# A change to a kernel

A Trainium2 kernel in raw Bass. Each change is traced through the code before it is run; then its result is given, and at the end why.

## The inputs

From the reference program:

~~~python
kernel_name = 'mk_prb_d1_jaxref_r8_9cd6d6'
~~~

The reference program's inputs, by name, type and shape:

~~~text
L0_attn_x: float32 [32, 256, 128]
L0_attn_W_x: float32 [256, 128]
L0_attn_b_x: float32 [256]
L0_attn_W_g: float32 [256, 128]
L0_attn_b_g: float32 [256]
L0_attn_conv_w: float32 [256, 1, 3]
L0_attn_conv_b: float32 [256]
L0_attn_A_raw: float32 [256, 16]
L0_attn_B_ssm: float32 [256, 16]
L0_attn_C_ssm: float32 [256, 16]
L0_attn_W_dt: float32 [256, 128]
L0_attn_b_dt: float32 [256]
L0_attn_W_out: float32 [128, 256]
L0_attn_b_out: float32 [128]
L0_attn_ln_g: float32 [128]
L0_attn_ln_b: float32 [128]
L0_ffn_W1: float32 [8, 128, 512]
L0_ffn_b1: float32 [8, 512]
L0_ffn_W2: float32 [8, 512, 128]
L0_ffn_b2: float32 [8, 128]
~~~

## The kernel

This version passes the check below. Parts that the changes do not touch are left out, as marked.

~~~python
from contextlib import ExitStack
import concourse.bass as bass
from concourse import mybir
ALU = mybir.AluOpType
ACT = mybir.ActivationFunctionType
AX_X = mybir.AxisListType.X
F32 = mybir.dt.float32
F32R = mybir.dt.float32r
BF16 = mybir.dt.bfloat16
I32 = mybir.dt.int32
U32 = mybir.dt.uint32
P = 128
Q = 32
NQ = P // Q
FT = 256
EPS = 1e-5
SOFT = 20.0
DT_MIN, DT_MAX = 0.001, 2.0
ROUND = 12582912.0
def ssm_moe_layer(nc, x, W_x, b_x, W_g, b_g, conv_w, conv_b, A_raw, B_ssm, C_ssm, W_dt, b_dt,
                  W_out, b_out, ln_g, ln_b, W1, b1, W2, b2, out):
    B, L, D = x.shape
    H, S = A_raw.shape
    E, _, DFF = W1.shape
    assert D == P and H % P == 0 and DFF % P == 0 and L % P == 0
    NTOK = B * L
    NT = NTOK // P
    HB = H // P
    KB = DFF // P
    NC = L // Q
    BC = B * NC
    CH = 512
    NCH = NTOK // CH
    TPC = CH // P
    NG = P // NQ
    NPAIR = HB * NG // 2
    PPB = NG // 2
    MAXT = (NTOK + E * (FT - 1)) // FT
    ROWS = (MAXT + 4) * FT
    PIECES = [0, NT // 8, NT // 2, NT]
    QT = len(PIECES) - 1
    NACT = [6, 12, 23]
    XT8 = NT // 8
    GB = 4
    NGATE = B // GB
    FH = FT // P
    CUT = [0, 4, 6, 8, 10, 12, 14, 16]
    NF = len(CUT) - 1
    NYP = 8
    NLOW = 3
    with ExitStack() as ctx:
        def sb(name, shape, dt=F32):
            return ctx.enter_context(nc.sbuf_tensor(name, shape, dt))
        def sem(name):
            return ctx.enter_context(nc.semaphore(name))
        xs_dram = nc.dram_tensor("sorted_tokens", [ROWS, D], F32).ap()
        ys_dram = nc.dram_tensor("sorted_outputs", [ROWS, D], F32).ap()
        zero_dram = nc.dram_tensor("zero_row", [1, NTOK // 2], F32).ap()
        xn_dram = nc.dram_tensor("normalised_tokens", [NTOK, D], F32).ap()
        RA = sb("RA", [P, NTOK])
        RB = sb("RB", [P, HB, NTOK])
        RC = sb("RC", [P, HB, NTOK])
        XN = RA[:, :].rearrange("p (t d) -> p t d", d=D)
        UT = [RA[:, :].rearrange("p (g c) -> p g c", g=NG), RC[:, 0, :].rearrange("p (g c) -> p g c", g=NG)]
        YT = [RC[:, 1, :], RA[:, :]]
        INTRA = RB[:, 0, 0:NTOK // 2].rearrange("p (g m) -> p g m", m=2 * Q)
        NGRP = HB * NG
        INJ = RB[:, 1, 0:NGRP * NQ * S].rearrange("p (g m) -> p g m", m=NQ * S)
        READ = RB[:, 1, NGRP * NQ * S:NGRP * NQ * S + NPAIR * P].rearrange("p (r m) -> p r m", m=P)
        RR = sb("RR", [P, 7 * CH], F32R)
        NSLOT = 4
        iot = sb("iot", [P, 2 + E])
        tile1, tile256, e64 = iot[:, 0:1], iot[:, 1:2], iot[:, 2:2 + E]
        need = sb("need", [P, 1], I32)
        needr = sb("needr", [1, MAXT + 4], I32)
        xh = [RR[:, s * CH:(s + 1) * CH] for s in range(2)]
        xl = [RR[:, (2 + s) * CH:(3 + s) * CH] for s in range(2)]
        PW = RR[:, 4 * CH:4 * CH + 2 * 3 * HB * P].rearrange("p (v j m) -> p v j m", v=2, m=P)
        W1h = [RR[:, o * DFF:(o + 1) * DFF] for o in (0, 1, 4)]
        W1l = [RR[:, o * DFF:(o + 1) * DFF] for o in (2, 3, 5)]
        XT = sb("XT", [P, 2 * FT], F32R)
        XTX = sb("XTX", [P, 4 * FT])
        XTF, XSIN = XTX[:, 0:2 * FT], XTX[:, 2 * FT:4 * FT]
        NTT = MAXT + 3
        TEXP = 26
        TZERO = 27
        assert TEXP < TZERO < NTOK // FT
        AR = sb("AR", [P, 11 * CH])
        ZERO = AR[:, 0:2 * CH]
        mb = [AR[:, (2 + s) * CH:(3 + s) * CH] for s in range(2)]
# ... lines 91 to 93 left out
        RAWX = sb("RAWX", [P, DFF])
        W1RAW = [AR[:, 3 * CH:4 * CH], AR[:, 9 * CH:10 * CH], AR[:, 10 * CH:11 * CH], RAWX[:, :]]
        def raw_slot(k):
            return k + 1 if k < 2 else 0 if k % 2 == 0 else 3
        def raw_loads(k):
            return sum(raw_slot(j) == raw_slot(k) for j in range(k + 1))
        HID = [AR[:, (4 + 2 * n) * CH:(6 + 2 * n) * CH].rearrange("p (k t) -> p k t", k=KB) for n in range(2)]
        YSB = AR[:, 8 * CH:9 * CH]
        TG = AR[:, 9 * CH:11 * CH]
        identity = sb("identity", [P, P])
        vrows = sb("vrows", [8 + E * KB, P])
        VC = sb("VC", [P, 8 + E * KB])
# ... lines 106 to 111 left out
        b2s = sb("b2s", [P, 3, D])
# ... lines 113 to 127 left out
        acc1 = sb("acc1", [P, HB, NCH])
# ... lines 129 to 131 left out
        dtv = sb("dtv", [P, HB, 2])
# ... lines 133 to 136 left out
        tsi = sb("tsi", [P, E], I32)
# ... lines 138 to 148 left out
        VG = (1, 3, 11, 12, 13, 15)
        def scaled(g):
            by_v = sum(v <= g for v in VG)
            return g + 1 - by_v, by_v
# ... lines 153 to 155 left out
        def carve(region, n, dt=F32):
            a = region[:, o[0]:o[0] + n]
            o[0] += n
            return a if dt == F32 else a.bitcast(dt)
        RC1 = RC[:, 1, :]
        WRAW = carve(RC1, (3 * HB + HB) * D).rearrange("p (j d) -> p j d", d=D)
        WT = carve(RC1, 3 * HB * P)
        WOP = carve(RC1, HB * P).rearrange("p (b h) -> p b h", b=HB)
        ST = carve(RC1, NT * 6).rearrange("p (t k) -> p t k", k=6)
# ... lines 165 to 167 left out
        OH = carve(RC1, E * NT // 2, BF16)
        PI = carve(RC1, E * NT)
        PA = carve(RC1, E * NT)
        ONE = carve(RC1, E * NT)
        NUL = carve(RC1, P // 2, BF16)
        ONEB = carve(RC1, P // 2, BF16)
# ... lines 174 to 179 left out
        EX = carve(RC1, NS2).rearrange("p (b s j) -> p b s j", b=HB, s=S)
        ER = carve(RC1, HB * S * Q).rearrange("p (b s j) -> p b s j", b=HB, s=S)
        KP = carve(RC1, HB * (2 * Q - 1)).rearrange("p (b j) -> p b j", b=HB)
        TA = carve(RC1, HB * (Q + 1) * Q)
        TB = carve(RC1, HB * (Q + 1) * Q)
        D0 = [AR[:, 0:2 * BC], RAWX[:, :]]
        SX = [AR[:, 2 * (n + 1) * BC:2 * (n + 2) * BC] for n in range(2)]
        NDUO = NPAIR // 2
        DPB = PPB // 2
        TB8 = 8
        NB8 = NT // TB8
        TC = TB8 * D
        def batch(region, k):
            return region[:, k * TC:(k + 1) * TC].rearrange("p (t d) -> p t d", d=D)
        NAR = NB8 // 2
        GA = [batch(AR[:, 3 * CH:], n) for n in range(NAR)] + [batch(RB[:, 0, NTOK // 2:], n) for n in range(NB8 - NAR)]
        TH = NTOK // 4
        VV = [batch(RB[:, 1, o4:], k) for o4 in (0, 2 * TH, TH, 3 * TH) for k in range(2)]
        assert NB8 == 8 and NG * P == NTOK // 2 and NG * NQ * S == NTOK // 4 and PPB * P == NTOK // 4
        PS = ctx.enter_context(nc.psum_tensor("PS", [P, 8, 512], F32))
        ps = [PS[:, n, :] for n in range(8)]
        XB = [batch(RC[:, 1, :], NB8 - NAR + n) for n in range(NAR - 1)] + [batch(XTX[:, :], 0)] + [batch(RB[:, 0, :], n) for n in range(NB8 - NAR)]
        def vpsum(t):
            return ps[(t // 4) % 8][:, (t % 4) * D:(t % 4 + 1) * D]
        def vv(t):
            return VV[t // TB8][:, t % TB8, :]
# ... lines 206 to 220 left out
        s_step2 = sem("sync_steps")
# ... lines 222 to 248 left out
        s_needr = sem("blocks_needed_in_a_row")
# ... lines 250 to 265 left out
        s_eexp = sem("decays_ready")
        s_jv = sem("iotas_ready")
        s_mat = sem("matrices_ready")
        s_zrow = sem("zero_row_stored")
        s_gdone = sem("gates_done")
        s_rzero = sem("reading_matrix_cleared")
        s_w1 = [sem(f"w1_loaded_{s}") for s in range(4)]
        s_w2 = [sem(f"w2_loaded_{s}") for s in range(3)]
        s_ws = sem("w1_split")
        s_b2 = sem("b2_pair_ready")
        s_xs = sem("sorted_tile_loaded")
        s_tt = sem("sorted_tile_transposed")
# ... lines 278 to 280 left out
        s_re = [sem(f"expert_{n}_relu") for n in "ab"]
        s_m2 = sem("expert_output_summed")
        s_ysb = sem("expert_output_in_sbuf")
        s_yad = sem("expert_bias_added")
        s_yst = sem("expert_output_stored")
# ... lines 286 to 304 left out
        ys_v = ys_dram.rearrange("(t h p) d -> t p h d", h=FH, p=P)
        xs_z = xs_dram.rearrange("(p r) d -> p (r d)", p=P)
        ZR = 2 * CH // D
        XSR = ROWS // P
        NZ = -(-XSR // ZR)
        YR = (ROWS - NTOK) // P
        NY = -(-YR // ZR)
# ... lines 312 to 321 left out
        NSMALL = len(small)
        def slot(i):
            return bass.ds((i & 1) * FT, FT)
        def tile_of(region, i):
            return region[:, slot(i)].rearrange("p (h d) -> p h d", h=FH)
        def gate_cols(n):
            return slice(n * GB * L, (n + 1) * GB * L)
        def expert_bounds(eng):
            eng.wait_ge(s_bnd, 1)
            return [0, *nc.values_load_multi_w_load_instructions(tsi[0:1, :], engines=(eng.engine,), min_val=1, max_val=MAXT)[1]]
        block = ctx.enter_context(nc.Block())
        @block.sync
        def _(sp):
# ... lines 335 to 337 left out
            for dst, src in small:
                sp.dma_start(dst, src, allow_slow_non_contiguous=True).then_inc(s_small, 16)
            sp.wait_ge(s_zero, 1)
            for n in range(NZ):
                w = min(ZR, XSR - n * ZR) * D
                sp.dma_start(xs_z[:, n * ZR * D:n * ZR * D + w], ZERO[:, 0:w]).then_inc(s_fill, 16)
            for n in range(NY):
                w = min(ZR, YR - n * ZR) * D
                sp.dma_start(ys_dram[NTOK:ROWS, :].rearrange("(p r) d -> p (r d)", p=P)[:, n * ZR * D:n * ZR * D + w],
                             ZERO[:, 0:w]).then_inc(s_fily, 16)
            sp.dma_start(zero_dram.rearrange("o (r c) -> (o r) c", c=2 * CH), ZERO[0:NTOK // (4 * CH), :]).then_inc(s_zrow, 16)
            for k in range(2):
                sp.dma_start(W1RAW[raw_slot(k)], W1[k]).then_inc(s_w1[raw_slot(k)], 16)
            sp.wait_ge(s_nrm, QT)
            sp.wait_ge(s_nra, QT)
            def store_xn(c):
                if c >= 2:
                    sp.wait_ge(s_xt[c % 2], c // 2)
                sp.dma_start(xn_v[:, c * TPC:(c + 1) * TPC, :], XN[:, c * TPC:(c + 1) * TPC, :]).then_inc(s_xnd, 16)
            def load_w1(k):
                sp.dma_start(W1RAW[raw_slot(k)], W1[k % E]).then_inc(s_w1[raw_slot(k)], 16)
            def load_w2(k):
                sp.dma_start(W2S[k % 3], W2[k % E].rearrange("(k p) d -> p k d", p=P)).then_inc(s_w2[k % 3], 16)
                sp.dma_start(b2s[:, k % 3, :], b2[k % E:k % E + 1, :].broadcast_to([P, D])).then_inc(s_w2[k % 3], 16)
            for c in range(6):
                store_xn(c)
            bounds = expert_bounds(sp)
            sp.wait_ge(s_need, 1)
            sp.dma_start(needr[:, :], need[0:MAXT + 4, 0:1], allow_slow_non_contiguous=True).then_inc(s_needr, 16)
            for c in range(6, 12):
                store_xn(c)
            sp.wait_ge(s_needr, 16)
            def wait_rows(i):
                sp.wait_ge(s_ready, sp.value_load(needr[0:1, i], min_val=1, max_val=NT))
            def load_tile(t):
                for q in range(NQ):
                    part = xs_v[q][t] if isinstance(t, int) else xs_v[q][bass.ds(t, 1)].rearrange("o b k a -> b (o k) a")
                    sp.dma_start(XSIN[Q * q:Q * q + Q, slot(t)].rearrange("p (k a) -> p k a", a=Q), part).then_inc(s_xs, 16)
            wait_rows(slice(0, 1))
            load_tile(0)
            sp.wait_ge(s_fill, 16 * NZ)
            sp.wait_ge(s_fily, 16 * NY)
            sp.wait_ge(s_zrow, 16)
            for s in range(2):
                load_w2(s)
            wait_rows(slice(1, 2))
            sp.wait_ge(s_xs, 16 * NQ)
            load_tile(1)
            for c in range(12, NCH):
                store_xn(c)
            sp.wait_ge(s_tt, 1)
            wait_rows(slice(2, 3))
            sp.wait_ge(s_xs, 2 * 16 * NQ)
            load_tile(2)
            for hb in range(HB):
# ... lines 393 to 396 left out
            load_w2(2)
            sp.wait_ge(s_tt, 2)
            wait_rows(slice(3, 4))
            sp.wait_ge(s_xs, 3 * 16 * NQ)
            load_tile(3)
            for g in range(E):
                if 1 <= g < E - 1:
                    sp.wait_ge(s_m2, bounds[g])
                    load_w2(g + 2)
                if 1 <= g <= E - 3:
                    if g == 1:
                        sp.wait_ge(s_ws, 3)
                    else:
                        sp.wait_ge(s_wps, g - 1)
                    load_w1(g + 3)
                with sp.Fori(bounds[g], bounds[g + 1]) as i:
                    sp.wait_ge(s_xs, i * (16 * NQ) + 4 * 16 * NQ)
                    sp.sem_inc(s_step2, 1)
                    sp.wait_ge(s_tt, i + 3)
                    sp.sem_inc(s_step2, 1)
                    wait_rows(bass.ds(i + 4, 1))
                    sp.sem_inc(s_step2, 1)
                    load_tile(i + 4)
                    sp.wait_ge(s_yad, i + 1)
                    sp.sem_inc(s_step2, 1)
                    sp.wait_ge(s_yst, i * 16 + 32)
                    sp.sem_inc(s_step2, 1)
                    sp.dma_start(ys_v[bass.ds(i, 1)].rearrange("o p h d -> p (o h) d"), tile_of(YSB, i)).then_inc(s_yst, 16)
            def load_x(n):
                sp.dma_start(XB[n], x_v[:, n * TB8:(n + 1) * TB8, :]).then_inc(s_xg[n], 16)
            def load_xn(n):
                sp.dma_start(VV[n], xn_v[:, n * TB8:(n + 1) * TB8, :]).then_inc(s_xr[n], 16)
            sp.wait_ge(s_xs, bounds[E] * (16 * NQ) + 4 * 16 * NQ)
            sp.sem_inc(s_step2, 1)
            sp.wait_ge(s_tt, bounds[E] + 3)
            sp.sem_inc(s_xs, 16 * NQ * (NTT - NTOK // FT - 4))
            sp.wait_ge(s_m2, bounds[E])
            sp.sem_inc(s_step2, 1)
            sp.wait_ge(s_yst, bounds[E] * 16 + 32)
            sp.sem_inc(s_step2, 1)
            sp.wait_ge(s_mat, 1)
            for n in range(NAR - 1):
                load_x(n)
            sp.wait_ge(s_tt, NTT)
            load_x(NAR - 1)
            sp.wait_ge(s_yps, PPB)
# ... lines 443 to 460 left out
        def _(pool):
            nc.gpsimd.memset(ZERO, 0.0).then_inc(s_zero, 1)
            nc.gpsimd.iota(jv[:, :], [[1, Q + 1]], base=0, channel_multiplier=0,
                           allow_small_or_imprecise_dtypes=True).then_inc(s_jv, 1)
            nc.gpsimd.iota(jr[:, :], [[-1, Q]], base=Q - 1, channel_multiplier=0,
                           allow_small_or_imprecise_dtypes=True).then_inc(s_jv, 1)
# ... lines 467 to 497 left out
            def prepare(g):
                pool.wait_ge(s_w2[g % 3], 32 * (g // 3 + 1))
                pool.wait_ge(s_w2[(g + 1) % 3], 32 * ((g + 1) // 3 + 1))
                if g >= 1:
                    pool.wait_ge(s_yad, bounds[g])
                nc.gpsimd.tensor_tensor(b2p[:, :], b2s[:, g % 3, :], b2s[:, (g + 1) % 3, :], ALU.add).then_inc(s_b2, 1)
                pool.wait_ge(s_b2, 3 * g + 1)
                nc.gpsimd.tensor_scalar(b2p[:, :], b2p[:, :], 0.5, 0.0, ALU.mult, ALU.add).then_inc(s_b2, 1)
                pool.wait_ge(s_b2, 3 * g + 2)
                pool.wait_ge(s_small, 16 * NSMALL)
                nc.gpsimd.tensor_tensor(b2p[:, :], b2p[:, :], lnb[:, :], ALU.add).then_inc(s_b2, 1)
                pool.wait_ge(s_b2, 3 * g + 3)
            bounds = expert_bounds(pool)
            pool.wait_ge(s_pos, 1)
            pool.wait_ge(s_fill, 16 * NZ)
            for t in range(NT + NSLOT):
# ... lines 514 to 525 left out
            def low_part(i):
                pool.wait_ge(s_xtr, i + 1)
                nc.gpsimd.tensor_tensor(XT[:, FT:2 * FT], XTF[:, slot(i)], XT[:, 0:FT].bitcast(F32), ALU.subtract
                                        ).then_inc(s_xlo, 1)
            for g in range(E):
# ... lines 531 to 534 left out
                                            ).then_inc(s_wps, 1)
                if g >= 1:
                    prepare(g)
                with pool.Fori(bounds[g], bounds[g + 1]) as i:
                    pool.wait_ge(s_ysb, i + 2)
                    nc.gpsimd.tensor_tensor(tile_of(YSB, i), tile_of(YSB, i), b2p[:, :].rearrange("p (o d) -> p o d", o=1).broadcast_to([P, FH, D]),
                                            ALU.add).then_inc(s_yad, 1)
                    with pool.If(i >= NLOW - 2):
                        with pool.If(i < bounds[E] - 1):
                            low_part(i + 2)
            pool.wait_ge(s_m2, bounds[E])
            pool.sem_inc(s_step, 1)
            pool.wait_ge(s_tt, bounds[E] + 3)
            pool.sem_inc(s_xlo, NTT - NTOK // FT)
            pool.wait_ge(s_yst, bounds[E] * 16 + 32)
            pool.sem_inc(s_step, 1)
            pool.wait_ge(s_mat, 1)
            early = 6 * NPAIR // 5
# ... lines 553 to 564 left out
        def _(act):
# ... lines 566 to 571 left out
            def quarter(q):
                act.wait_ge(s_lnv, q + 1)
                c = slice(PIECES[q], PIECES[q + 1])
                nc.scalar.activation(lt[5][:, c], lt[1][:, c], ACT.Ln, bias=epst).then_inc(s_act, 1)
                act.wait_ge(s_act, q + 1)
                nc.scalar.activation(rstd[:, c], lt[5][:, c], ACT.Exp, scale=-0.5).then_inc(s_lny, 1)
            def high(s, i):
                act.wait_ge(s_xt[s], i + 1)
                if not isinstance(i, int) or i:
                    act.wait_ge(s_pr[2][HB - 1], i * 2 + (s - 1))
                nc.scalar.activation(xh[s], ps[s], ACT.Copy, accum_out=sumx[:, bass.ds(i * 2 + s, 1)]).then_inc(s_hi[s], 1)
            def normalise(q):
                act.wait_ge(s_nmr, q + 1)
                for t in range(PIECES[q + 1] - NACT[q], PIECES[q + 1]):
                    if t == NT - 12:
                        high(0, 0)
                        high(1, 0)
                    ins = nc.scalar.activation(XN[:, t, :], XN[:, t, :], ACT.Identity, scale=rstd[:, t:t + 1],
                                               bias=nmr[:, t:t + 1])
                ins.then_inc(s_nra, 1)
            def weights():
                act.wait_ge(s_wt, 4 * HB)
                PWH = PW[:, 0, :, :].rearrange("p j m -> p (j m)")
                for b, n in ((0, 4 * P), (1, 2 * P)):
                    w = slice(b * 4 * P, b * 4 * P + n)
                    nc.scalar.activation(WT[:, w], ps[b][:, 0:n], ACT.Copy).then_inc(s_wr, 1)
                    nc.scalar.activation(PWH[:, w], ps[b][:, 0:n], ACT.Copy).then_inc(s_wh, 1)
                nc.scalar.activation(WoT[:, :, :].rearrange("p b d -> p (b d)"), ps[3][:, 2 * P:4 * P], ACT.Copy).then_inc(s_wo, 1)
            for q in range(QT):
                quarter(q)
                if q == QT - 1:
                    act.wait_ge(s_vt, 1)
                    nc.scalar.activation(VC[:, :], ps[2][:, 0:8 + E * KB], ACT.Copy).then_inc(s_vc, 1)
                normalise(q)
                if q == QT - 2:
                    weights()
            def gate_input(c):
                for hb in range(HB):
                    act.wait_ge(s_pr[2][hb], c + 1)
                    nc.scalar.activation(RC[:, hb, bass.ds(c * CH, CH)], ps[6 + hb], ACT.Identity,
                                         bias=bg[:, hb:hb + 1]).then_inc(s_ge[hb], 1)
            def softplus(c, blocks=range(HB)):
                for hb in blocks:
                    act.wait_ge(s_min[hb], c + 1)
                    nc.scalar.activation(eb[hb], mb[hb], ACT.Exp).then_inc(s_exp[hb], 1)
                    act.wait_ge(s_exp[hb], c + 1)
                    nc.scalar.activation(eb[hb], eb[hb], ACT.Ln, bias=1.0, accum_out=acc1[:, hb, bass.ds(c, 1)]
                                         ).then_inc(s_ln[hb], 1)
            act.wait_ge(s_vc, 1)
            bounds = expert_bounds(act)
            act.wait_ge(s_pos, 1)
            softplus(0)
            high(0, 1)
# ... lines 625 to 639 left out
            def high_weights(k):
                act.wait_ge(s_w1[raw_slot(k)], 16)
                nc.scalar.activation(W1h[k], W1RAW[raw_slot(k)], ACT.Copy).then_inc(s_wsh, 1)
            high_weights(0)
            act.wait_ge(s_tt, 1)
            nc.scalar.activation(XT[:, 0:FT], XTF[:, 0:FT], ACT.Copy).then_inc(s_xtr, 1)
            softplus(NCH - 1)
            act.wait_ge(s_pr[2][HB - 1], NCH)
            high_weights(1)
            gate_input(NCH - 1)
            NPIECE = HB * NGATE
            RCF = RC[:, :, :].rearrange("p b t -> p (b t)")
            def gate_piece(n):
                z = RCF[:, bass.ds(n * (GB * L), GB * L)]
                nc.scalar.activation(z, z, ACT.Tanh, scale=0.5).then_inc(s_sig, 1)
            def place_tile(i):
                act.wait_ge(s_tt, i + 1)
                act.wait_ge(s_xlo, i)
                nc.scalar.activation(XT[:, 0:FT], XTF[:, slot(i)], ACT.Copy).then_inc(s_xtr, 1)
            def hidden(g, i):
                for n in range(2):
                    e = (g + n) % E
                    for k in range(KB):
                        if k % 2 == 0:
                            act.wait_ge(s_m1[n], i * KB + (k + 2))
                        nc.scalar.activation(HID[n][:, k, :], ps[2 * n + k // 2][:, (k % 2) * FT:(k % 2 + 1) * FT],
                                             ACT.Relu, bias=B1C[:, e, k:k + 1]).then_inc(s_re[n], 1)
            def output(i):
                act.wait_ge(s_m2, i + 1)
                act.wait_ge(s_yst, i * 16 + 16)
                for h in range(FH):
                    ins = nc.scalar.activation(YSB[:, bass.ds((i & 1) * FT + h * D, D)], ps[5 + h][:, 0:D], ACT.Copy, scale=0.5)
                ins.then_inc(s_ysb, 1)
# ... lines 673 to 681 left out
            def expert_tile(g, i):
                hidden(g, i)
                place_tile(i + 1)
                if g < 2:
                    with act.If(i < NPIECE):
                        gate_piece(nc.s_assert_within(i, 0, NPIECE - 1, skip_runtime_bounds_check_because="the If"))
                with act.If(i == TEXP):
                    act.wait_ge(s_earg, 1)
                    nc.scalar.activation(EX, EX, ACT.Exp).then_inc(s_eexp, 1)
                    nc.scalar.activation(ER, ER, ACT.Exp).then_inc(s_eexp, 1)
                with act.If(i == TZERO):
                    act.wait_ge(s_gdone, 1)
                    act.wait_ge(s_zrow, 16)
                    act.dma_start(RB[:, 1, NTOK // 2:NTOK], zero_dram.broadcast_to([P, NTOK // 2])).then_inc(s_rzero, 16)
                output(i)
            for g in range(E):
                if g == 2:
# ... lines 699 to 701 left out
                if 1 <= g < E - 1:
                    k = g + 2
                    act.wait_ge(s_m2, bounds[g])
                    act.wait_ge(s_w1[raw_slot(k)], 16 * raw_loads(k))
                    nc.scalar.activation(W1h[k % 3], W1RAW[raw_slot(k)], ACT.Copy).then_inc(s_wph, 1)
# ... lines 707 to 713 left out
            def decay(q):
                if q >= 2:
                    act.wait_ge(s_scan, q - 1)
                for k in range(2):
                    r = 2 * q + k
                    nc.scalar.activation(D0[q % 2][:, k * BC:(k + 1) * BC], cmask[:, :], ACT.Identity,
                                         scale=A32[:, r:r + 1]).then_inc(s_d0, 1)
# ... lines 721 to 731 left out
            def scale_groups(k):
                act.wait_ge(s_fr, k + 1)
                for g in range(CUT[k], CUT[k + 1]):
                    if g in VG:
                        continue
                    for t in range(4 * g, 4 * g + 4):
                        j = t - 4 * CUT[k]
                        ins = nc.scalar.activation(vv(t), vpsum(t), ACT.Copy, scale=fs[k % 3][3][:, j:j + 1])
                    ins.then_inc(s_fn, 1)
# ... lines 741 to 758 left out
        def _(dve):
            count = [0]
            def link(ins):
                count[0] += 1
                ins.then_inc(s_dve, 1)
                dve.wait_ge(s_dve, count[0])
            V = nc.vector
# ... lines 766 to 776 left out
            def refine(v, y, a, b_):
                link(V.tensor_tensor(a, y, y, ALU.mult))
                link(V.tensor_tensor(b_, a, v, ALU.mult))
                link(V.tensor_scalar(a, b_, -0.5, 1.5, ALU.mult, ALU.add))
                link(V.tensor_tensor(y, y, a, ALU.mult))
            def variance(st, m, v, t1, t2):
                V.tensor_tensor(m, st[:, :, 1], st[:, :, 4], ALU.add)
                V.tensor_tensor(t1, st[:, :, 1], st[:, :, 4], ALU.subtract)
                link(V.tensor_tensor(v, st[:, :, 2], st[:, :, 5], ALU.add))
                link(V.scalar_tensor_tensor(t2, t1, 0.25, t1, ALU.mult, ALU.mult))
                V.tensor_scalar(m, m, 0.5, None, ALU.mult)
                link(V.scalar_tensor_tensor(t1, v, 1.0 / D, t2, ALU.mult, ALU.add))
# ... lines 789 to 805 left out
            def scales(q):
                c = slice(PIECES[q], PIECES[q + 1])
                link(V.tensor_tensor(xd[:, c, :], XN[:, c, 0:2], mean[:, c].rearrange("p (t o) -> p t o", o=1).broadcast_to(
                    [P, PIECES[q + 1] - PIECES[q], 2]), ALU.subtract))
                dve.wait_ge(s_lny, q + 1)
                y, a, b_ = rstd[:, c], lt[7][:, c], lt[8][:, c]
                link(V.tensor_tensor(a, y, y, ALU.mult))
                link(V.scalar_tensor_tensor(b_, lt[1][:, c], EPS, a, ALU.add, ALU.mult))
                link(V.tensor_scalar(a, b_, -0.5, 1.5, ALU.mult, ALU.add))
                link(V.tensor_tensor(y, y, a, ALU.mult))
                V.scalar_tensor_tensor(nmr[:, c], mean[:, c], -1.0, rstd[:, c], ALU.mult, ALU.mult).then_inc(s_nmr, 1)
# ... lines 817 to 836 left out
            def low(s, i):
                dve.wait_ge(s_hi[s], i + 1)
                V.tensor_tensor(xl[s], ps[s], xh[s].bitcast(F32), ALU.subtract).then_inc(s_lo[s], 1)
# ... lines 840 to 860 left out
            def clamp(c, hb):
                dve.wait_ge(s_pr[0][hb], c + 1)
                if not isinstance(c, int) or c:
                    dve.wait_ge(s_exp[hb], c)
                V.scalar_tensor_tensor(mb[hb], ps[2 + hb], bdt[:, hb:hb + 1], softc.broadcast_to([P, CH]), ALU.add, ALU.min,
                                       accum_out=acc2[:, hb, bass.ds(c, 1)]).then_inc(s_min[hb], 1)
            def split_low(k):
                dve.wait_ge(s_wsh, k + 1)
                V.tensor_tensor(W1l[k % 3], W1RAW[raw_slot(k)], W1h[k % 3].bitcast(F32), ALU.subtract).then_inc(s_ws, 1)
            def low_tile(i):
                dve.wait_ge(s_xtr, i + 1)
                V.tensor_tensor(XT[:, FT:2 * FT], XTF[:, slot(i)], XT[:, 0:FT].bitcast(F32), ALU.subtract
                                ).then_inc(s_xlo, 1)
            done = [0]
            def tiles_to(n):
                for i in range(done[0], min(n, NTT)):
                    dve.wait_ge(s_xs, 16 * NQ * (i + 1))
                    if i >= 2:
                        dve.wait_ge(s_xlo, i - 1)
                        dve.wait_ge(s_tt, i - 1)
                    V.transpose(XTF[:, slot(i)].rearrange("p (k b) -> p k b", b=Q),
                                XSIN[:, slot(i)].rearrange("p (k a) -> p k a", a=Q)).then_inc(s_tt, 1)
                    done[0] = i + 1
# ... lines 884 to 935 left out
            def ahead(j):
                return (10 * j + 64) // 20
            def split_weights(k):
                dve.wait_ge(s_w1[raw_slot(k)], 16 * raw_loads(k))
                V.tensor_copy(W1h[k % 3], W1RAW[raw_slot(k)]).then_inc(s_wsh, 1)
                split_low(k)
# ... lines 942 to 975 left out
                dve.wait_ge(s_min[hb], NCH)
                dve.wait_ge(s_ln[hb], NCH)
            dve.wait_ge(s_sumr, 1)
            V.tensor_reduce(dtv[:, :, 0], acc1[:, :, :], AX_X, ALU.add).then_inc(s_gdone, 1)
            link(V.tensor_reduce(dtv[:, :, 1], acc2[:, :, :], AX_X, ALU.add))
            link(V.tensor_tensor(dtv[:, :, 1], bdtm[:, :], dtv[:, :, 1], ALU.subtract))
            link(V.tensor_tensor(dtv[:, :, 0], dtv[:, :, 0], dtv[:, :, 1], ALU.add))
# ... lines 983 to 1016 left out
            link(V.tensor_reduce(quad[:, :], identity[:, :].rearrange("p (q i) -> p q i", q=NQ), AX_X, ALU.add))
            link(V.tensor_tensor(odd[:, :], quad[:, 0:2], quad[:, 2:4], ALU.add))
            tiles_to(29)
            dve.wait_ge(s_eexp, 1)
            V.tensor_scalar(sv[:, :, :], EX[:, :, :, 1], -1.0, None, ALU.add)
            link(V.tensor_scalar(sv2[:, :, :], Aneg[:, :, :], 1e-6, None, ALU.add))
            link(V.reciprocal(sv2[:, :, :], sv2[:, :, :]))
# ... lines 1024 to 1026 left out
            KT = TA[:, 0:HB * Q * S].rearrange("p (b j s) -> p b j s", b=HB, s=S)
# ... lines 1028 to 1034 left out
            TO = TA[:, 0:HB * Q * Q].rearrange("p (b i j) -> p b i j", b=HB, j=Q)
            TT = TB[:, 0:HB * Q * Q].rearrange("p (b g i) -> p b g i", b=HB, i=Q)
# ... lines 1037 to 1045 left out
            IE = TA[:, 0:HB * S * Q].rearrange("p (b s j) -> p b s j", b=HB, s=S)
            IT = TB[:, 0:HB * S * Q].rearrange("p (b g s) -> p b g s", b=HB, s=S)
# ... lines 1048 to 1061 left out
            RD = TA.rearrange("p (b i x) -> p b i x", b=HB, x=Q)
# ... lines 1063 to 1072 left out
                                  RD[:, hb])
            link(ins)
            tiles_to(35)
            dve.wait_ge(s_rzero, 16)
            RT = TB.rearrange("p (r a i) -> p a r i", a=2, i=Q + 1)
            for ab in range(2):
                for q in range(NQ):
# ... lines 1080 to 1085 left out
                    tiles_to(36)
            link(ins)
            link(V.tensor_tensor(A32[:, :], AP2[:, 0, :], AP2[:, 1, :], ALU.add))
            bounds = expert_bounds(dve)
            tiles_to(MAXT)
            dve.wait_ge(s_re[0], bounds[E] * KB)
            for n in range(2):
                ins = V.memset(ps[n][:, :].rearrange("p (b c) -> p b c", c=NC)[:, :, 0], 0.0)
            ins.then_inc(s_mat, 1)
            tiles_to(MAXT + 1)
            def y_piece(hb, n):
                if n == 0:
                    dve.wait_ge(s_yev, (hb + 1) * PPB)
                if hb == 0 and NB8 - NAR <= n < NB8 - 1:
                    dve.wait_ge(s_xb, n - (NB8 - NAR) + 1)
                w = BC // NYP
                V.transpose(YT[hb][:, n * w * Q:(n + 1) * w * Q].rearrange("p (c i) -> p c i", i=Q),
                            UT[hb][:, :, n * w:(n + 1) * w].rearrange("p g c -> p c g")).then_inc(s_ytr, 1)
            def add_x(n):
                dve.wait_ge(s_gat[n], 16 * TB8)
                dve.wait_ge(s_xg[n], 16)
                V.tensor_tensor(GA[n], GA[n], XB[n], ALU.add).then_inc(s_xb, 1)
            XQ = (DPB - 3, DPB + 1, DPB + 4)
            dve.wait_ge(s_m2, bounds[E])
            for q in range(NDUO):
                if q >= 2:
                    dve.wait_ge(s_yps, 2 * q - 2)
# ... lines 1113 to 1124 left out
            def scale_batch(k):
                w = 4 * (CUT[k + 1] - CUT[k])
                sq, a, _, y, b_ = (f[:, 0:w] for f in fs[k % 3])
                dve.wait_ge(s_fy, k + 1)
                link(V.tensor_tensor(a, y, y, ALU.mult))
                link(V.scalar_tensor_tensor(b_, sq, EPS * D, a, ALU.add, ALU.mult))
                link(V.scalar_tensor_tensor(a, b_, -0.5 / D, c15.broadcast_to([P, w]), ALU.mult, ALU.add))
                V.tensor_tensor(y, y, a, ALU.mult).then_inc(s_fr, 1)
            def scale_gain(g):
                k = max(j for j in range(NF) if CUT[j] <= g)
                dve.wait_ge(s_fr, k + 1)
                for t in range(4 * g, 4 * g + 4):
                    j = t - 4 * CUT[k]
                    ins = V.scalar_tensor_tensor(vv(t), vpsum(t), fs[k % 3][3][:, j:j + 1], lng[:, :], ALU.mult, ALU.mult)
                ins.then_inc(s_fp, 1)
            def by_scalar(n):
                return [g for g in (2 * n, 2 * n + 1) if g not in VG]
            def gain(n):
                w = 4 * len(by_scalar(n))
                dve.wait_ge(s_fn, scaled(by_scalar(n)[-1])[0])
                part = VV[n][:, 0:w, :]
                V.tensor_tensor(part, part, lng[:, :].rearrange("p (o d) -> p o d", o=1).broadcast_to([P, w, D]), ALU.mult
                                ).then_inc(s_fg, 1)
            def add_base(n):
                dve.wait_ge(s_fg, sum(len(by_scalar(m)) > 0 for m in range(n + 1)))
                dve.wait_ge(s_fp, scaled(2 * n + 1)[1])
                dve.wait_ge(s_xb, n + 1)
                V.tensor_tensor(VV[n], VV[n], GA[n], ALU.add).then_inc(s_fo, 1)
# ... lines 1153 to 1190 left out
            for h in (1, 0):
# ... lines 1192 to 1195 left out
                else:
                    gain(n)
                    dve.wait_ge(s_fg, sum(len(by_scalar(m)) > 0 for m in range(n + 1)))
                V.tensor_tensor(part, part, GA[n][:, 4 * h:4 * h + 4, :], ALU.add).then_inc(s_fo, 1)
        @block.tensor
        def _(pe):
            T = nc.tensor
# ... lines 1203 to 1211 left out
            R = 8 + E * KB
            T.transpose(ps[2][:, 0:R], vrows[:, :], identity[0:R, 0:R]).then_inc(s_vt, 1)
            def transpose_chunk(s, i):
                t0 = (i * 2 + s) * TPC
                q = sum(t0 >= b for b in PIECES[1:])
                pe.wait_ge(s_nrm, q + 1)
                pe.wait_ge(s_nra, q + 1)
                if i:
                    pe.wait_ge(s_lo[s], i)
                for t in range(TPC):
                    ins = T.transpose(ps[s][:, t * P:(t + 1) * P], XN[:, t0 + t, :], identity[:, :])
                ins.then_inc(s_xt[s], 1)
# ... lines 1224 to 1226 left out
            pe.wait_ge(s_oh, 1)
            T.matmul(ps[6], NUL, OH, start=True, stop=True).then_inc(s_rank, 1)
            T.matmul(ps[7], ONEB, OH, start=True, stop=True).then_inc(s_rank, 1)
            def project(s, i, parts=range(3)):
                c = i * 2 + s
                pe.wait_ge(s_lo[s], i + 1)
                for j in parts:
                    free = (s_min, s_ue, s_ge)[j]
                    for hb in range(HB):
                        if not isinstance(c, int) or c:
                            pe.wait_ge(free[hb], c)
                        n, bank = j * HB + hb, ps[2 + 2 * j + hb]
                        T.matmul(bank, PW[:, 0, n, :], xh[s], start=True, stop=False)
                        T.matmul(bank, PW[:, 0, n, :], xl[s], start=False, stop=False)
                        T.matmul(bank, PW[:, 1, n, :], xh[s], start=False, stop=True).then_inc(s_pr[j][hb], 1)
            pe.wait_ge(s_wl, 1)
            pe.wait_ge(s_wo, 1)
            pe.wait_ge(s_vc, 1)
            project(0, 0, [0, 1])
            pe.wait_ge(s_rkd, 1)
            project(0, 0, [2])
            transpose_chunk(0, 1)
            project(1, 0, [0, 1])
            bounds = expert_bounds(pe)
            project(1, 0, [2])
            for i in range(1, NCH // 2 - 1):
                transpose_chunk(1, i)
                project(0, i)
                transpose_chunk(0, i + 1)
                project(1, i)
            i = NCH // 2 - 1
# ... lines 1258 to 1268 left out
            for g in range(E):
# ... lines 1270 to 1273 left out
                with pe.Fori(bounds[g], bounds[g + 1]) as i:
                    pe.wait_ge(s_xlo, i + 1)
                    for n in range(2):
# ... lines 1277 to 1281 left out
                        for k in range(KB):
# ... lines 1283 to 1285 left out
                            T.matmul(bank, W1h[slot][:, w], XT[:, FT:2 * FT], start=False, stop=False)
                            T.matmul(bank, W1l[slot][:, w], XT[:, 0:FT], start=False, stop=True).then_inc(s_m1[n], 1)
                    if g == 0:
                        pe.wait_ge(s_ue[1], NCH)
# ... lines 1290 to 1316 left out
            def out_bank(r, w):
                return ps[2 + 2 * (r % 3) + w][:, 0:BC]
# ... lines 1319 to 1344 left out
            def first_half(n):
                pe.wait_ge(s_ytr, n * NYP // (NT // 4) + 1)
                pe.wait_ge(s_xr[n // 2], 16)
                if n >= 8:
                    pe.wait_ge(s_fn, scaled(n - 8)[0])
                    pe.wait_ge(s_fp, scaled(n - 8)[1])
                T.matmul(ps[n % 8].rearrange("p (t d) -> p t d", d=D), first[:, :],
                         bop[:, :].rearrange("p (o d) -> p o d", o=1).broadcast_to([P, 4, D]), start=True, stop=False)
                T.matmul(ps[n % 8], identity[:, :], VV[n // 2][:, 4 * (n % 2):4 * (n % 2) + 4, :].rearrange("p t d -> p (t d)"),
                         start=False, stop=False)
                for t in range(4 * n, 4 * n + 4):
                    T.matmul(vpsum(t), YT[0][:, t * P:(t + 1) * P], WoT[:, 0, :], start=False, stop=False)
            def second_half(n):
                pe.wait_ge(s_ytr, NYP + n * NYP // (NT // 4) + 1)
                for t in range(4 * n, 4 * n + 4):
                    ins = T.matmul(vpsum(t), YT[1][:, t * P:(t + 1) * P], WoT[:, 1, :], start=False, stop=(t % 4 == 3))
                ins.then_inc(s_po, 1)
# ... lines 1362 to 1368 left out
_INS = ['x', 'W_x', 'b_x', 'W_g', 'b_g', 'conv_w', 'conv_b', 'A_raw', 'B_ssm', 'C_ssm', 'W_dt', 'b_dt', 'W_out', 'b_out',
        'ln_g', 'ln_b']
_INS = ['L0_attn_' + n for n in _INS] + ['L0_ffn_' + n for n in ('W1', 'b1', 'W2', 'b2')]
_OUTS = [((32, 256, 128), 'float32')]
def kernel(**inputs):
# ... lines 1374 to 1379 left out
    for name in _INS:
        a = _np.ascontiguousarray(inputs[name])
        arrays[f"in_{name}_dram"] = a
        args.append(nc.dram_tensor(f"in_{name}_dram", a.shape, _mybir.dt.from_np(a.dtype), kind="ExternalInput").ap())
    for i, (shape, dtype) in enumerate(_OUTS):
        dt = _mybir.dt.from_np(_np.dtype(dtype))
        args.append(nc.dram_tensor(f"out_{i}_dram", shape, dt, kind="ExternalOutput").ap())
# ... lines 1387 to 1391 left out
~~~

## The check

Each version is built for the chip and then run in the instruction-level simulator with its race detector on. The run must end, and the outputs must be finite and agree with the reference within bounds. A version can fail by a data race, a semaphore race, a deadlock, NaN or inf, wrong values, a read of memory that it has not written, or a refusal by the build. The simulator fills memory that was never written with NaN and refuses most reads of bytes that still belong to an earlier tile.

## Change 1, to the kernel above

~~~diff
--- before.py
+++ after.py
@@ -36,7 +36,7 @@
     NPAIR = HB * NG // 2
     PPB = NG // 2
     MAXT = (NTOK + E * (FT - 1)) // FT
-    ROWS = (MAXT + 4) * FT
+    ROWS = (MAXT + 3) * FT
     PIECES = [0, NT // 8, NT // 2, NT]
     QT = len(PIECES) - 1
     NACT = [6, 12, 23]
@@ -55,7 +55,6 @@
             return ctx.enter_context(nc.semaphore(name))
         xs_dram = nc.dram_tensor("sorted_tokens", [ROWS, D], F32).ap()
         ys_dram = nc.dram_tensor("sorted_outputs", [ROWS, D], F32).ap()
-        zero_dram = nc.dram_tensor("zero_row", [1, NTOK // 2], F32).ap()
         xn_dram = nc.dram_tensor("normalised_tokens", [NTOK, D], F32).ap()
         RA = sb("RA", [P, NTOK])
         RB = sb("RB", [P, HB, NTOK])
@@ -72,7 +71,7 @@
         iot = sb("iot", [P, 2 + E])
         tile1, tile256, e64 = iot[:, 0:1], iot[:, 1:2], iot[:, 2:2 + E]
         need = sb("need", [P, 1], I32)
-        needr = sb("needr", [1, MAXT + 4], I32)
+        needr = sb("needr", [1, MAXT + 3], I32)
         xh = [RR[:, s * CH:(s + 1) * CH] for s in range(2)]
         xl = [RR[:, (2 + s) * CH:(3 + s) * CH] for s in range(2)]
         PW = RR[:, 4 * CH:4 * CH + 2 * 3 * HB * P].rearrange("p (v j m) -> p v j m", v=2, m=P)
@@ -83,8 +82,7 @@
         XTF, XSIN = XTX[:, 0:2 * FT], XTX[:, 2 * FT:4 * FT]
         NTT = MAXT + 3
         TEXP = 26
-        TZERO = 27
-        assert TEXP < TZERO < NTOK // FT
+        assert TEXP < NTOK // FT
         AR = sb("AR", [P, 11 * CH])
         ZERO = AR[:, 0:2 * CH]
         mb = [AR[:, (2 + s) * CH:(3 + s) * CH] for s in range(2)]
@@ -266,9 +264,6 @@
         s_eexp = sem("decays_ready")
         s_jv = sem("iotas_ready")
         s_mat = sem("matrices_ready")
-        s_zrow = sem("zero_row_stored")
-        s_gdone = sem("gates_done")
-        s_rzero = sem("reading_matrix_cleared")
         s_w1 = [sem(f"w1_loaded_{s}") for s in range(4)]
         s_w2 = [sem(f"w2_loaded_{s}") for s in range(3)]
         s_ws = sem("w1_split")
@@ -326,9 +321,10 @@
             return region[:, slot(i)].rearrange("p (h d) -> p h d", h=FH)
         def gate_cols(n):
             return slice(n * GB * L, (n + 1) * GB * L)
-        def expert_bounds(eng):
+        def expert_bounds(eng, groups=range(1, E + 1)):
             eng.wait_ge(s_bnd, 1)
-            return [0, *nc.values_load_multi_w_load_instructions(tsi[0:1, :], engines=(eng.engine,), min_val=1, max_val=MAXT)[1]]
+            c = slice(groups[0] - 1, groups[-1])
+            return [*nc.values_load_multi_w_load_instructions(tsi[0:1, c], engines=(eng.engine,), min_val=1, max_val=MAXT)[1]]
         block = ctx.enter_context(nc.Block())
         @block.sync
         def _(sp):
@@ -345,7 +341,6 @@
                 w = min(ZR, YR - n * ZR) * D
                 sp.dma_start(ys_dram[NTOK:ROWS, :].rearrange("(p r) d -> p (r d)", p=P)[:, n * ZR * D:n * ZR * D + w],
                              ZERO[:, 0:w]).then_inc(s_fily, 16)
-            sp.dma_start(zero_dram.rearrange("o (r c) -> (o r) c", c=2 * CH), ZERO[0:NTOK // (4 * CH), :]).then_inc(s_zrow, 16)
             for k in range(2):
                 sp.dma_start(W1RAW[raw_slot(k)], W1[k]).then_inc(s_w1[raw_slot(k)], 16)
             sp.wait_ge(s_nrm, QT)
@@ -361,9 +356,9 @@
                 sp.dma_start(b2s[:, k % 3, :], b2[k % E:k % E + 1, :].broadcast_to([P, D])).then_inc(s_w2[k % 3], 16)
             for c in range(6):
                 store_xn(c)
-            bounds = expert_bounds(sp)
+            bounds = [0, *expert_bounds(sp)]
             sp.wait_ge(s_need, 1)
-            sp.dma_start(needr[:, :], need[0:MAXT + 4, 0:1], allow_slow_non_contiguous=True).then_inc(s_needr, 16)
+            sp.dma_start(needr[:, :], need[0:MAXT + 3, 0:1], allow_slow_non_contiguous=True).then_inc(s_needr, 16)
             for c in range(6, 12):
                 store_xn(c)
             sp.wait_ge(s_needr, 16)
@@ -377,7 +372,6 @@
             load_tile(0)
             sp.wait_ge(s_fill, 16 * NZ)
             sp.wait_ge(s_fily, 16 * NY)
-            sp.wait_ge(s_zrow, 16)
             for s in range(2):
                 load_w2(s)
             wait_rows(slice(1, 2))
@@ -399,37 +393,52 @@
             wait_rows(slice(3, 4))
             sp.wait_ge(s_xs, 3 * 16 * NQ)
             load_tile(3)
+            sp.wait_ge(s_tt, 3)
+            wait_rows(slice(4, 5))
+            sp.wait_ge(s_xs, 4 * 16 * NQ)
+            load_tile(4)
+            def store_tile(i):
+                sp.wait_ge(s_yad, i + 1)
+                sp.sem_inc(s_step2, 1)
+                sp.wait_ge(s_yst, i * 16 + 32)
+                sp.sem_inc(s_step2, 1)
+                sp.dma_start(ys_v[bass.ds(i, 1)].rearrange("o p h d -> p (o h) d"), tile_of(YSB, i)).then_inc(s_yst, 16)
+            def expert_tile(i):
+                store_tile(i - 1)
+                with sp.If(i >= 2):
+                    sp.wait_ge(s_xs, i * (16 * NQ) + 3 * 16 * NQ)
+                    sp.sem_inc(s_step2, 1)
+                    sp.wait_ge(s_tt, i + 2)
+                    sp.sem_inc(s_step2, 1)
+                    wait_rows(bass.ds(i + 3, 1))
+                    sp.sem_inc(s_step2, 1)
+                    load_tile(i + 3)
             for g in range(E):
-                if 1 <= g < E - 1:
-                    sp.wait_ge(s_m2, bounds[g])
-                    load_w2(g + 2)
                 if 1 <= g <= E - 3:
                     if g == 1:
                         sp.wait_ge(s_ws, 3)
                     else:
                         sp.wait_ge(s_wps, g - 1)
                     load_w1(g + 3)
-                with sp.Fori(bounds[g], bounds[g + 1]) as i:
-                    sp.wait_ge(s_xs, i * (16 * NQ) + 4 * 16 * NQ)
-                    sp.sem_inc(s_step2, 1)
-                    sp.wait_ge(s_tt, i + 3)
-                    sp.sem_inc(s_step2, 1)
-                    wait_rows(bass.ds(i + 4, 1))
-                    sp.sem_inc(s_step2, 1)
-                    load_tile(i + 4)
-                    sp.wait_ge(s_yad, i + 1)
-                    sp.sem_inc(s_step2, 1)
-                    sp.wait_ge(s_yst, i * 16 + 32)
-                    sp.sem_inc(s_step2, 1)
-                    sp.dma_start(ys_v[bass.ds(i, 1)].rearrange("o p h d -> p (o h) d"), tile_of(YSB, i)).then_inc(s_yst, 16)
+                if 1 <= g < E - 1:
+                    sp.wait_ge(s_m2, bounds[g])
+                    load_w2(g + 2)
+                if g == 0:
+                    with sp.If(bounds[1] > 1):
+                        with sp.Fori(1, bounds[1]) as i:
+                            expert_tile(i)
+                else:
+                    with sp.Fori(bounds[g], bounds[g + 1]) as i:
+                        expert_tile(i)
+            store_tile(bounds[E] - 1)
             def load_x(n):
                 sp.dma_start(XB[n], x_v[:, n * TB8:(n + 1) * TB8, :]).then_inc(s_xg[n], 16)
             def load_xn(n):
                 sp.dma_start(VV[n], xn_v[:, n * TB8:(n + 1) * TB8, :]).then_inc(s_xr[n], 16)
-            sp.wait_ge(s_xs, bounds[E] * (16 * NQ) + 4 * 16 * NQ)
+            sp.wait_ge(s_xs, bounds[E] * (16 * NQ) + 3 * 16 * NQ)
             sp.sem_inc(s_step2, 1)
             sp.wait_ge(s_tt, bounds[E] + 3)
-            sp.sem_inc(s_xs, 16 * NQ * (NTT - NTOK // FT - 4))
+            sp.sem_inc(s_xs, 16 * NQ * (NTT - NTOK // FT - 3))
             sp.wait_ge(s_m2, bounds[E])
             sp.sem_inc(s_step2, 1)
             sp.wait_ge(s_yst, bounds[E] * 16 + 32)
@@ -507,7 +516,8 @@
                 pool.wait_ge(s_small, 16 * NSMALL)
                 nc.gpsimd.tensor_tensor(b2p[:, :], b2p[:, :], lnb[:, :], ALU.add).then_inc(s_b2, 1)
                 pool.wait_ge(s_b2, 3 * g + 3)
-            bounds = expert_bounds(pool)
+            total, = expert_bounds(pool, [E])
+            bounds = [0, *expert_bounds(pool, [1])]
             pool.wait_ge(s_pos, 1)
             pool.wait_ge(s_fill, 16 * NZ)
             for t in range(NT + NSLOT):
@@ -535,18 +545,19 @@
                                             ).then_inc(s_wps, 1)
                 if g >= 1:
                     prepare(g)
+                    bounds += expert_bounds(pool, [g + 1])
                 with pool.Fori(bounds[g], bounds[g + 1]) as i:
                     pool.wait_ge(s_ysb, i + 2)
                     nc.gpsimd.tensor_tensor(tile_of(YSB, i), tile_of(YSB, i), b2p[:, :].rearrange("p (o d) -> p o d", o=1).broadcast_to([P, FH, D]),
                                             ALU.add).then_inc(s_yad, 1)
                     with pool.If(i >= NLOW - 2):
-                        with pool.If(i < bounds[E] - 1):
+                        with pool.If(i < total - 1):
                             low_part(i + 2)
-            pool.wait_ge(s_m2, bounds[E])
+            pool.wait_ge(s_m2, total)
             pool.sem_inc(s_step, 1)
-            pool.wait_ge(s_tt, bounds[E] + 3)
+            pool.wait_ge(s_tt, total + 3)
             pool.sem_inc(s_xlo, NTT - NTOK // FT)
-            pool.wait_ge(s_yst, bounds[E] * 16 + 32)
+            pool.wait_ge(s_yst, total * 16 + 32)
             pool.sem_inc(s_step, 1)
             pool.wait_ge(s_mat, 1)
             early = 6 * NPAIR // 5
@@ -618,7 +629,7 @@
                     nc.scalar.activation(eb[hb], eb[hb], ACT.Ln, bias=1.0, accum_out=acc1[:, hb, bass.ds(c, 1)]
                                          ).then_inc(s_ln[hb], 1)
             act.wait_ge(s_vc, 1)
-            bounds = expert_bounds(act)
+            bounds = [0, *expert_bounds(act)]
             act.wait_ge(s_pos, 1)
             softplus(0)
             high(0, 1)
@@ -689,10 +700,6 @@
                     act.wait_ge(s_earg, 1)
                     nc.scalar.activation(EX, EX, ACT.Exp).then_inc(s_eexp, 1)
                     nc.scalar.activation(ER, ER, ACT.Exp).then_inc(s_eexp, 1)
-                with act.If(i == TZERO):
-                    act.wait_ge(s_gdone, 1)
-                    act.wait_ge(s_zrow, 16)
-                    act.dma_start(RB[:, 1, NTOK // 2:NTOK], zero_dram.broadcast_to([P, NTOK // 2])).then_inc(s_rzero, 16)
                 output(i)
             for g in range(E):
                 if g == 2:
@@ -976,7 +983,7 @@
                 dve.wait_ge(s_min[hb], NCH)
                 dve.wait_ge(s_ln[hb], NCH)
             dve.wait_ge(s_sumr, 1)
-            V.tensor_reduce(dtv[:, :, 0], acc1[:, :, :], AX_X, ALU.add).then_inc(s_gdone, 1)
+            V.tensor_reduce(dtv[:, :, 0], acc1[:, :, :], AX_X, ALU.add)
             link(V.tensor_reduce(dtv[:, :, 1], acc2[:, :, :], AX_X, ALU.add))
             link(V.tensor_tensor(dtv[:, :, 1], bdtm[:, :], dtv[:, :, 1], ALU.subtract))
             link(V.tensor_tensor(dtv[:, :, 0], dtv[:, :, 0], dtv[:, :, 1], ALU.add))
@@ -1017,6 +1024,8 @@
             link(V.tensor_reduce(quad[:, :], identity[:, :].rearrange("p (q i) -> p q i", q=NQ), AX_X, ALU.add))
             link(V.tensor_tensor(odd[:, :], quad[:, 0:2], quad[:, 2:4], ALU.add))
             tiles_to(29)
+            for n in range(NCH // 2, NCH):
+                V.memset(RB[:, 1, n * CH:(n + 1) * CH], 0.0)
             dve.wait_ge(s_eexp, 1)
             V.tensor_scalar(sv[:, :, :], EX[:, :, :, 1], -1.0, None, ALU.add)
             link(V.tensor_scalar(sv2[:, :, :], Aneg[:, :, :], 1e-6, None, ALU.add))
@@ -1073,7 +1082,6 @@
                                   RD[:, hb])
             link(ins)
             tiles_to(35)
-            dve.wait_ge(s_rzero, 16)
             RT = TB.rearrange("p (r a i) -> p a r i", a=2, i=Q + 1)
             for ab in range(2):
                 for q in range(NQ):
@@ -1086,9 +1094,9 @@
                     tiles_to(36)
             link(ins)
             link(V.tensor_tensor(A32[:, :], AP2[:, 0, :], AP2[:, 1, :], ALU.add))
-            bounds = expert_bounds(dve)
+            total, = expert_bounds(dve, [E])
             tiles_to(MAXT)
-            dve.wait_ge(s_re[0], bounds[E] * KB)
+            dve.wait_ge(s_re[0], total * KB)
             for n in range(2):
                 ins = V.memset(ps[n][:, :].rearrange("p (b c) -> p b c", c=NC)[:, :, 0], 0.0)
             ins.then_inc(s_mat, 1)
@@ -1106,7 +1114,7 @@
                 dve.wait_ge(s_xg[n], 16)
                 V.tensor_tensor(GA[n], GA[n], XB[n], ALU.add).then_inc(s_xb, 1)
             XQ = (DPB - 3, DPB + 1, DPB + 4)
-            dve.wait_ge(s_m2, bounds[E])
+            dve.wait_ge(s_m2, total)
             for q in range(NDUO):
                 if q >= 2:
                     dve.wait_ge(s_yps, 2 * q - 2)
@@ -1227,7 +1235,7 @@
             pe.wait_ge(s_oh, 1)
             T.matmul(ps[6], NUL, OH, start=True, stop=True).then_inc(s_rank, 1)
             T.matmul(ps[7], ONEB, OH, start=True, stop=True).then_inc(s_rank, 1)
-            def project(s, i, parts=range(3)):
+            def project(s, i, parts=range(3), with_bounds=range(0)):
                 c = i * 2 + s
                 pe.wait_ge(s_lo[s], i + 1)
                 for j in parts:
@@ -1239,6 +1247,8 @@
                         T.matmul(bank, PW[:, 0, n, :], xh[s], start=True, stop=False)
                         T.matmul(bank, PW[:, 0, n, :], xl[s], start=False, stop=False)
                         T.matmul(bank, PW[:, 1, n, :], xh[s], start=False, stop=True).then_inc(s_pr[j][hb], 1)
+                        if n < len(with_bounds):
+                            bounds.extend(expert_bounds(pe, [with_bounds[n]]))
             pe.wait_ge(s_wl, 1)
             pe.wait_ge(s_wo, 1)
             pe.wait_ge(s_vc, 1)
@@ -1246,12 +1256,11 @@
             pe.wait_ge(s_rkd, 1)
             project(0, 0, [2])
             transpose_chunk(0, 1)
-            project(1, 0, [0, 1])
-            bounds = expert_bounds(pe)
-            project(1, 0, [2])
+            bounds = [0]
+            project(1, 0, with_bounds=range(1, 5))
             for i in range(1, NCH // 2 - 1):
                 transpose_chunk(1, i)
-                project(0, i)
+                project(0, i, with_bounds=range(5, E + 1) if i == 1 else range(0))
                 transpose_chunk(0, i + 1)
                 project(1, i)
             i = NCH // 2 - 1
~~~

### Trace

1. Hunks in order.
- `ROWS` becomes (MAXT+3)*FT, `zero_dram` goes, `needr` is one entry shorter, and `TZERO` goes.
- `s_zrow`, `s_gdone` and `s_rzero` go.
- `expert_bounds` takes a range of groups and no longer prepends 0.
- SP: zero-row store and its wait go. Tile 4 is preloaded. The store of tile i-1 moves into trip i, the load becomes i+3, and `load_w1` precedes `load_w2`. The last store follows the loops, and the tail counts become +3 and NTT-32-3.
- Pool: `total`, with bounds read one group at a time.
- ACT: zero DMA into RB[:,1,4096:8192] goes.
- DVE: eight memsets replace it, and only `total` is read.
- PE: bounds are read between projections.

2. Numbers. NTOK=8192, FT=256, CH=512, NCH=16, NT=64. The two `with_bounds` ranges and the assert constants fit E=8, so MAXT=(8192+2040)//256=39 and NTT=42. ROWS=10752. XSR=84 and ZR=8 give NZ=11, the last piece having 4 rows. YR=20 gives NY=3, the last again having 4. Both fills cover their ranges exactly. `ys_v` has 42 tiles.

3. Can an index run out? The largest loop i is 38, so i+3=41, inside 42 entries of `needr` and 42 tiles. `store_tile(i - 1)` starts at 0 for g=0, because the loop starts at 1. For g≥1 `min_val=1` keeps i-1≥0. Closed.

4. Count of tiles loaded, T=bounds[E]. Preloads are 0..4; trips 2..T-1 load 5..T+2, so T+3 tiles. The tail waits for 64T+192, exactly that. The increment adds 64*7, giving (T+10)*64; with T≥32 that reaches 42*64, DVE's last wait. Closed.

5. XSIN slots. Tile 4 goes to slot 0 after `s_tt >= 3`, so tile 2 has been transposed out of slot 0. In trip 2, `s_xs >= 320` means tiles 0..4 have landed and `s_tt >= 4` means tile 3 has left slot 1; tile 5 follows. In trip 10, tile 13 enters slot 1 after s_tt≥12, with tile 11 gone. Trip T-1 has the same form. Each load waits for the full count of the previous ones, so no partial DMA increments can satisfy a wait.

6. Stores. `store_tile(i)` waits for s_yad≥i+1 and s_yst≥16i+32, the same values as before. ACT `output(i)` waits for 16i+16, meaning store i-2 has finished. SP issues store i-2 in trip i-1, or in the last trip of the previous group when that falls there. Tile T-1 is stored after the loops, before `s_yst >= 16T+32` is awaited. Every tile is stored once; with bounds[1]=1 the `If` skips the loop and the first trip of group 1 stores tile 0.

7. Does loading tile n after store n-4 make a cycle? The load needs s_yad≥n-3. DVE's transpose of tile n needs s_xlo≥n-1, the low part of tile n-2. For n≥5 Pool makes it in trip n-4, after that trip's add has raised s_yad to n-3. So the later load needs no count of `s_yad` that the transpose did not already need. Tiles up to 4 are preloaded. No new cycle.

8. Group boundaries: SP now stands at `s_wps`/`s_ws` and `s_m2 >= bounds[g]` while store bounds[g]-1 is not issued. PE's tile bounds[g]-1 needs outputs before it, hence stores up to bounds[g]-4 at most; those are issued. For g=1 `s_ws >= 3` guards raw slot 0 (k=2 split before k=4). For g=2 k=5 goes to slot 3 after s_wps≥1, the split of k=3. The swapped order keeps its guards.

9. `load_w2(g + 2)` overwrites b2s slot (g-1)%3, which Pool `prepare(g - 1)` reads. The old loop ended with s_yad≥bounds[g]; now only s_yad≥bounds[g]-1 has been seen. Can the read still be pending? With four tiles in the group, the seen count is bounds[g-1]+3, which includes adds after prepare. With a single-tile group it is only bounds[g-1], which comes before prepare, and s_m2 does not cover Pool. So the order depends on each of groups 0 to 5 having two or more tiles. The average is 8192/8/256=4 tiles; routing is not printed, and a one-tile group needs at most 256 tokens. A possible fault, not one shown for these inputs.

10. The DVE memsets write RB[:,1,4096:8192]. NG=32, S=16: INJ takes 64*64=4096 columns and READ 32*128=4096, so the region is exactly READ. Who used it earlier? The old DMA waited for `s_gdone`, raised by the DVE reduction after the waits on s_min, s_ln and s_sumr. The memsets come later in that same queue, strict FIFO by the Trainium skill's PSUM page, so they inherit those waits.

11. Are the zeros down before READ is filled? The Trainium skill's VectorE page warns that DRAIN does not make same-engine read-after-write safe. Here several `link` calls, each waiting for a later DVE instruction's completion, lie between the memsets and the `RT` writes. PE is behind later increments such as `s_mat`. An fp32 memset into SBUF is legal. Closed.

12. Removing `s_gdone`'s increment leaves the `dtv[:, :, 0]` reduction unlinked. Its reader is the third link after it, two completed waits later. No printed line still uses the three removed semaphores.

13. Bounds. Pool starts with [0,b1]; at g=1 `prepare(1)` uses bounds[1], then b2 is appended before `Fori`. The last trip appends b8. DVE uses `total` only. PE: project(1,0) has n=0..5, appending groups 1..4 at n=0..3; project(0,1) appends 5..8. Nine entries precede the expert loops, and earlier projections pass range(0).

14. PE now waits for `s_bnd` after n=0 of chunk 1 instead of after n=3. Could `s_bnd` need n=1? Clamp of chunk 1 needs s_exp≥1, which ACT makes after its own bounds wait, so clamp(1) cannot precede it. The lines that raise s_bnd and s_ue are left out; nothing printed makes a cycle.

15. Forecast. The riskiest new access is the b2s reload against `prepare`, closed for groups of at least two tiles by `sp.wait_ge(s_yad, i + 1)` in the preceding trips. The memset is closed by DVE order and the links. The expected result is a pass; the remaining risk is a small group giving a data race, or an unseen line before `s_bnd`.

Verdict before the run: it passes the check (chance of passing: 82 in 100).

### Result

The version failed with a data race.

~~~text
RaceCondition: Single-core race (core 0)
WRITE(b2s) without proper synchronization with prior op READ(b2s) which is Pool instruction #169, but this WRITE is only synchronized with Pool instructions through #168. The current op is SDMA packets on HWDGE queue of SP (qSPDynamicHW) engines 0,1,2,3,4,5,6,7,8,9,10,11,12,13,14,15 (#213 on engine 0).
Prior Instruction I-1937 :  PL TensorTensor wait:S[expert_bias_added]>=R[Pool_tmp_load_tsi_1880] out=[dt.float32@b2p_set:[[128, 128], [1, 128]]] in=[dt.float32@b2s_set:[[384, 128], [1, 128]], dt.float32@b2s_set+128:[[384, 128], [1, 128]]] op=AluOpType.add  update:S[b2_pair_ready]++1
Current Instruction I-757 :  SP DMACopy out=[dt.float32@b2s_set:[[384, 128], [1, 128]]] in=[dt.float32@in_L0_ffn_b2_dram_set+768:[[0, 128], [1, 128]]] queue=qSPDynamicHW mode=Copy oob_is_err=True cce_op=AluOpType.bypass single_packet=False ant_dge_precooked=True  update:S[w2_loaded_0]+=16
~~~

## Trying a fix

Step 9 found this. `b2` offset 768 is row 6, so `load_w2(6)` at g=4 writes slot 0; Pool #169 is the first add of `prepare(3)`, reading slots 0 and 1. SP holds Pool only through #168. A wait on that add, `s_b2` at 3*g-2, supplies the order for any group size.

~~~diff
--- before.py
+++ after.py
@@ -423,4 +423,5 @@
                 if 1 <= g < E - 1:
                     sp.wait_ge(s_m2, bounds[g])
+                    sp.wait_ge(s_b2, 3 * g - 2)
                     load_w2(g + 2)
                 if g == 0:
~~~

The count 3*(g-1)+1 is raised by the only instruction of `prepare(g - 1)` that reads `b2s`, and Pool's own waits order later increments after it. That call needs only weights already loaded and Pool's adds through tile bounds[g-1]-1, whose stores are already issued, so no cycle appears. The place of `prepare(0)` is left out, likely before the loops. The memsets of `RB`, perhaps not yet reached, could still expose a hidden race with an unprinted reader. Chance of passing: 84 in 100.

The patched version passed the check.

The pass confirms that waiting for `prepare(g - 1)`'s first add closes the reported race, and no further fault shows in the simulator; the patched version was not run on a chip. It cures the fault. The wait also holds back the `W2S` load, which needs only `s_m2`; splitting `load_w2` would free it. The moved stores and early loads stay. That `prepare(0)` comes before the loops is a guess at left-out lines, and the memsets were tested only in the whole.

## Why change 1 failed

A DMA may overwrite bytes only after their last reader has finished, and a wait on an engine's progress helps only if that progress is ordered after the reader. `s_m2` follows PE, which does not wait for b2p. Before the change, the last trip's `sp.wait_ge(s_yad, i + 1)` put SP past an add that follows `prepare(g - 1)`, for any non-empty group. The change takes one count off what SP has seen: it is now `bounds[g]` - 1, which after a one-tile group is a count raised before `prepare(g - 1)`. At g=4 the message therefore points to a group 3 of one tile. The rule comes from the code and the message. The Trainium skill's overview page calls unsynced access by independent engines a real hazard, so a late Pool could read the wrong bias on a chip.

The trace in hindsight. Step 9 found the exact place and the right arithmetic, then set the fault aside because the average is 4 tiles and the routing is not printed. An average over groups sets no lower bound on the smallest one. `expert_bounds` loads with `min_val=1`, which step 3 used, and step 6 considered bounds[1]=1. Nothing in the code asks for two tiles in a group.

Step 15 named the small group as the remaining risk, yet the verdict was a pass at 82 in 100. Step 8's "The swapped order keeps its guards" holds, since the swap itself drops no wait. The `b2s` guard went with the moved store, which step 8 did not count. The tile total of step 4 and the `s_yst` values of step 6 hold on recount.

To carry over. When a store and its wait are moved one trip later in a loop with runtime bounds, recount what that wait covered for buffers reloaded after the loop, using the shortest trip count that the bounds allow. A guard that holds only for two or more trips is an open fault where the code allows a single trip.
